# A change to a kernel

A Trainium2 kernel in raw Bass. Each change is traced through the code before it is run; then its result is given, and at the end why.

## The inputs

From the reference program:

~~~python
kernel_name = 'mk_adj_preln_d1_adj_r2_7eca2c'
_drawn_inputs = setup_inputs
def setup_inputs(seed: int=0):
    np.random.seed(seed)
    _w = jnp.asarray
    def _rec_inputs():
        import jax
        import jax.numpy as jnp
        _gk = jax.random.key(seed)
        x = -0.0002928 + 1 * jax.random.normal(jax.random.fold_in(_gk, 1), (8, 1024, 256), jnp.float32)
        _a = jax.random.bernoulli(jax.random.fold_in(_gk, 2), 0.00390625, (1024, 1024))
        _af = _a.astype(jnp.float32)
        adj = _af
        return (x, adj)
    x, adj = _rec_inputs()
    def _L0_gnn_setup():
        import jax, jax.numpy as jnp
        import numpy as np
        B, N, D, H = (4, 1024, 256, 8)
        HD = D // H
        key = jax.random.key(seed)
        ks = jax.random.split(key, 10)
        x = jax.random.normal(ks[0], (B, N, D), dtype=jnp.float32)
        adj = (jax.random.uniform(ks[1], (N, N)) < 0.1).astype(jnp.float32)
        s = 1.0 / np.sqrt(D)
        Wq = jax.random.normal(ks[2], (D, D), dtype=jnp.float32) * s
        Wk = jax.random.normal(ks[3], (D, D), dtype=jnp.float32) * s
        Wv = jax.random.normal(ks[4], (D, D), dtype=jnp.float32) * s
        Wo = jax.random.normal(ks[5], (D, D), dtype=jnp.float32) * s
        bq = jnp.zeros((D,), jnp.float32)
        bk = jnp.zeros((D,), jnp.float32)
        bv = jnp.zeros((D,), jnp.float32)
        bo = jnp.zeros((D,), jnp.float32)
        return {'x': x, 'adj': adj, 'Wq': Wq, 'bq': bq, 'Wk': Wk, 'bk': bk, 'Wv': Wv, 'bv': bv, 'Wo': Wo, 'bo': bo}
    _L0_gnn_all = _L0_gnn_setup()
    _L0_gnn_in = {k: v for k, v in _L0_gnn_all.items() if k in ('Wq', 'bq', 'Wk', 'bk', 'Wv', 'bv', 'Wo', 'bo')}
    del _L0_gnn_all
    return {'x': x, 'adj': adj, 'L0_gnn_Wq': _L0_gnn_in['Wq'], 'L0_gnn_bq': _L0_gnn_in['bq'], 'L0_gnn_Wk': _L0_gnn_in['Wk'], 'L0_gnn_bk': _L0_gnn_in['bk'], 'L0_gnn_Wv': _L0_gnn_in['Wv'], 'L0_gnn_bv': _L0_gnn_in['bv'], 'L0_gnn_Wo': _L0_gnn_in['Wo'], 'L0_gnn_bo': _L0_gnn_in['bo']}
def setup_inputs(seed=0):
    import zlib
    import numpy as np
    out = dict(_drawn_inputs(seed))
    spreads = {'L0_gnn_bq': (0.0, 0.664),
     'L0_gnn_bk': (0.0, 0.8),
     'L0_gnn_bv': (0.0, 0.1),
     'L0_gnn_bo': (0.0, 0.1)}
    factors = {}
    for name, (base, spread) in spreads.items():
        noise = np.random.default_rng([zlib.crc32(name.encode()), seed]).standard_normal(out[name].shape)
        drawn = base * np.exp(spread * noise) if base else spread * noise
        out[name] = jnp.asarray(drawn.astype(out[name].dtype))
    for name, factor in factors.items():
        out[name] = (out[name] * factor).astype(out[name].dtype)
    return out
~~~

## The kernel

This version passes the check below.

~~~python
from contextlib import ExitStack
import concourse.bass as bass
from concourse import mybir
F32 = mybir.dt.float32
F32R = mybir.dt.float32r
ALU = mybir.AluOpType
ACT = mybir.ActivationFunctionType
P = 128
DMA = 16
def graph_attention(nc, x, adj, Wq, bq, Wk, bk, Wv, bv, Wo, bo, out):
    B, N, D = x.shape
    HD = 32
    HG = P // HD
    G = D // P
    TILES = N // P
    QH = 512
    HALVES = N // QH
    QT = QH // P
    CHUNKS = G * HALVES
    CU = HG * QT
    U = CHUNKS * CU
    QUARTERS = N // 256
    AHEAD = 3
    RING = AHEAD + 1
    SCALE = -float(HD) ** -0.5
    REP = 4 * HG * DMA
    PREP = [("q", 1, 0, 0), ("k", (1, 0), 4, 0), ("v", (1, 0), 5, 0), ("v", (1, 1), 6, 0), ("k", (1, 1), 8, 0),
            ("q", 2, 14, 0), ("q", 3, 30, 0),
            ("h", 0, 32, 1), ("h", 1, 33, 1), ("h", 2, 40, 1), ("h", 3, 41, 1),
            ("k", (0, 0), 42, 1), ("v", (0, 0), 43, 1), ("v", (0, 1), 44, 1), ("k", (0, 1), 46, 1),
            ("o", (0, 0), 49, 0), ("o", (0, 1), 50, 0), ("q", 0, 52, 1),
            ("o", (1, 0), U, 0), ("o", (1, 1), U, 0)]
    FIRST = [("h", 0), ("h", 1), ("h", 2), ("h", 3), ("k", (0, 0)), ("k", (0, 1)),
             ("v", (0, 0)), ("v", (0, 1)), ("q", 0)]
    STATS_AT = {18: 0, 20: 1, 35: 2, 37: 3}
    NTH = {"h": {q: q + 1 for q in range(QUARTERS)},
           "qk": {("k", (0, 0)): 1, ("k", (0, 1)): 2, ("q", 0): 3, ("q", 1): 4, ("k", (1, 0)): 5, ("k", (1, 1)): 6,
                  ("q", 2): 7, ("q", 3): 8},
           "v": {(0, 0): 1, (0, 1): 2, (1, 0): 3, (1, 1): 4},
           "o": {(0, 0): 1, (0, 1): 2, (1, 0): 3, (1, 1): 4}}
    OPERANDS_FOR_CHUNK = [3, 4, 7, 8]
    def nth(b, what, arg):
        if what in "qk":
            return 8 * b + NTH["qk"][(what, arg)]
        return 4 * b + NTH[what][arg]
    def prep_at(s, last):
        return [(w, a, n) for w, a, at, n in PREP if at == s and not (last and n)]
    def wait_for(eng, semaphore, count, apart=False):
        if isinstance(count, int) and count <= 0:
            return
        eng.wait_ge(semaphore, count)
        if apart:
            eng.sem_inc(wait_passed, 1)
    with ExitStack() as ctx:
        def sb(name, shape, dt=F32):
            return ctx.enter_context(nc.sbuf_tensor(name, shape, dt))
        def ps(name, shape):
            return ctx.enter_context(nc.psum_tensor(name, shape, F32))
        def sem(name):
            return ctx.enter_context(nc.semaphore(name))
        mask = sb("mask", [P, TILES, N])
        k4 = [sb(f"k4_{g}", [P, HG, N], F32R) for g in range(G)]
        q4 = [sb(f"q4_{i}", [P, HG, QH], F32R) for i in range(2)]
        split_hi = sb("split_hi", [P, QH], F32R)
        split_lo = sb("split_lo", [P, QH], F32R)
        v_sb = [sb(f"v_{g}", [P, TILES, P]) for g in range(G)]
        ring = sb("ring", [P, RING, N])
        probs_t = sb("probs_t", [P, HG, TILES, QH])
        xh = sb("xh", [P, 2, 2, D])
        h_t = sb("h_t", [P, G, N])
        attn_t = sb("attn_t", [P, HALVES + 1, QH])
        res = sb("res", [P, 2, 2, D])
        wq_sb, wk_sb, wv_sb, wo_sb = (sb(n, [P, G, D]) for n in ("wq_sb", "wk_sb", "wv_sb", "wo_sb"))
        bq_sb, bk_sb = sb("bq_sb", [P, G]), sb("bk_sb", [P, G])
        bv_sb, bo_sb = sb("bv_sb", [P, D]), sb("bo_sb", [P, D])
        ident = sb("ident", [P, P])
        rowmin, rowsum, rowinv = (sb(n, [P, RING]) for n in ("rowmin", "rowsum", "rowinv"))
        stats = sb("stats", [P, 2, 6])
        moments = sb("moments", [P, 2, 2])
        var_eps, rstd, minus_half = (sb(n, [P, 2]) for n in ("var_eps", "rstd", "minus_half"))
        scores = [ps(f"scores_{i}", [P, N]) for i in range(2)]
        block_t = [ps(f"block_t_{i}", [P, QT * P]) for i in range(2)]
        attn = ps("attn", [P, QH])
        prep = ps("prep", [P, QH])
        adj_loaded = [sem(f"adj_loaded_{i}") for i in range(TILES)]
        wk_loaded, wq_loaded, wv_loaded, wo_loaded = (sem(f"w{n}_loaded") for n in "kqvo")
        biases_loaded = sem("biases_loaded")
        x_loaded = [sem(f"x_loaded_{i}") for i in range(2)]
        res_loaded = [sem(f"res_loaded_{i}") for i in range(2)]
        y_stored = [sem(f"y_stored_{i}") for i in range(2)]
        ident_zeroed, ident_ready = sem("ident_zeroed"), sem("ident_ready")
        half_ready, mask_ready, wq_scaled = sem("half_ready"), sem("mask_ready"), sem("wq_scaled")
        bn_done, aggr_done, var_ready, rstd_ready = (sem(n) for n in ("bn_done", "aggr_done", "var_ready", "rstd_ready"))
        xn_ready = sem("xn_ready")
        product = {"h": sem("h_product"), "qk": sem("qk_product"), "v": sem("v_product"), "o": sem("o_product")}
        h_ready, hi_ready, split_ready, v_ready, y_ready = (
            sem(n) for n in ("h_ready", "hi_ready", "split_ready", "v_ready", "y_ready"))
        spread_done = sem("spread_done")
        res_biased = sem("res_biased")
        scores_ready = sem("scores_ready")
        masked_ready = sem("masked_ready")
        exp_ready = sem("exp_ready")
        inv_ready = sem("inv_ready")
        probs_ready = sem("probs_ready")
        block_ready = [sem(f"block_ready_{i}") for i in range(2)]
        block_taken = [sem(f"block_taken_{i}") for i in range(2)]
        half_used = [sem(f"half_used_{i}") for i in range(2)]
        attn_taken = sem("attn_taken")
        wait_passed = sem("wait_passed")
        def unit(u):
            return u // (HALVES * CU), u // CU % HALVES, u // QT % HG, u % QT
        def quarter_view(t, b, q):
            return t[b, q * 256:(q + 1) * 256, :].rearrange("(t p) d -> p t d", p=P)
        block = ctx.enter_context(nc.Block())
        @block.sync
        def _(sp):
            def spread(b, what, arg):
                wait_for(sp, split_ready, nth(b, what, arg), apart=True)
                back = CU * (arg - 1) if what == "q" else HALVES * CU * (arg[0] - 1)
                wait_for(sp, scores_ready, U * b + back, apart=True)
                for j in range(HG):
                    for r in range(4):
                        if what == "k":
                            part = (split_hi, split_hi, split_lo, split_lo)[r]
                            dst = k4[arg[0]][r * HD:(r + 1) * HD, j, arg[1] * QH:(arg[1] + 1) * QH]
                        else:
                            part = (split_hi, split_lo)[r % 2]
                            dst = q4[arg % 2][r * HD:(r + 1) * HD, j, :]
                        sp.dma_start(dst.bitcast(F32), part[j * HD:(j + 1) * HD, :].bitcast(F32)).then_inc(spread_done, DMA)
            def load_x(b, q):
                sp.dma_start(xh[:, q % 2, :, :], quarter_view(x, b, q)).then_inc(x_loaded[q % 2], DMA)
            def load_res(b, half):
                for p in range(2):
                    wait_for(sp, y_stored[p], DMA * (2 * b + half), apart=True)
                    sp.dma_start(res[:, p, :, :], quarter_view(x, b, 2 * half + p)).then_inc(res_loaded[p], DMA)
            def store_y(b, half):
                for p in range(2):
                    wait_for(sp, y_ready, nth(b, "o", (half, p)), apart=True)
                    sp.dma_start(quarter_view(out, b, 2 * half + p), res[:, p, :, :]).then_inc(y_stored[p], DMA)
            load_x(0, 0)
            load_x(0, 1)
            for v, t in ((bq, bq_sb), (bk, bk_sb)):
                sp.dma_start(t[:, :], v.rearrange("(g p) -> p g", p=P),
                             allow_slow_non_contiguous=True).then_inc(biases_loaded, DMA)
            for v, t in ((bv, bv_sb), (bo, bo_sb)):
                sp.dma_start(t[:, :], v.partition_broadcast(P)).then_inc(biases_loaded, DMA)
            for q in (2, 3):
                wait_for(sp, product["h"], nth(0, "h", q - 2), apart=True)
                load_x(0, q)
            for what, arg in FIRST:
                if what in "qk":
                    spread(0, what, arg)
            def batch(b, last):
                spread(b, "q", 1)
                spread(b, "k", (1, 0))
                spread(b, "k", (1, 1))
                if not last:
                    wait_for(sp, product["h"], nth(b, "h", QUARTERS - 1), apart=True)
                    load_x(b + 1, 0)
                    load_x(b + 1, 1)
                spread(b, "q", 2)
                load_res(b, 0)
                spread(b, "q", 3)
                if not last:
                    for q in (2, 3):
                        wait_for(sp, product["h"], nth(b + 1, "h", q - 2), apart=True)
                        load_x(b + 1, q)
                    spread(b + 1, "k", (0, 0))
                    spread(b + 1, "k", (0, 1))
                store_y(b, 0)
                load_res(b, 1)
                if not last:
                    spread(b + 1, "q", 0)
                store_y(b, 1)
            batch(0, False)
            with sp.Fori(1, B - 1) as b:
                batch(b, False)
            batch(B - 1, True)
            for p in range(2):
                sp.wait_ge(y_stored[p], DMA * 2 * B)
        @block.tensor
        def _(pe):
            def prep_product(b, what, arg):
                if what == "h":
                    wait_for(pe, xn_ready, nth(b, "h", arg))
                    for c in range(G):
                        for t in range(2):
                            mm = pe.transpose(prep[:, (2 * c + t) * P:(2 * c + t + 1) * P],
                                              xh[:, arg % 2, t, c * P:(c + 1) * P], ident[:, :])
                    mm.then_inc(product["h"], 1)
                elif what in "qk":
                    g, half = divmod(arg, HALVES) if what == "q" else arg
                    w = wq_sb if what == "q" else wk_sb
                    for c in range(G):
                        mm = pe.matmul(prep[:, :], w[:, c, g * P:(g + 1) * P], h_t[:, c, half * QH:(half + 1) * QH],
                                       start=(c == 0), stop=(c == G - 1))
                    mm.then_inc(product["qk"], 1)
                elif what == "v":
                    g, half = arg
                    for t in range(QT):
                        at = half * QH + t * P
                        for c in range(G):
                            mm = pe.matmul(prep[:, t * P:(t + 1) * P], h_t[:, c, at:at + P],
                                           wv_sb[:, c, g * P:(g + 1) * P], start=(c == 0), stop=(c == G - 1))
                    mm.then_inc(product["v"], 1)
                else:
                    half, pair = arg
                    wait_for(pe, attn_taken, CHUNKS * b + HALVES + half + 1)
                    for t in range(2):
                        at = (2 * pair + t) * P
                        for g in range(G):
                            mm = pe.matmul(prep[:, t * D:(t + 1) * D], attn_t[:, half if g == 0 else HALVES, at:at + P],
                                           wo_sb[:, g, :], start=(g == 0), stop=(g == G - 1))
                    mm.then_inc(product["o"], 1)
            def prep_bank_free(b, what, arg):
                free = {"h": h_ready, "q": split_ready, "k": split_ready, "v": v_ready, "o": y_ready}[what]
                wait_for(pe, free, nth(b, what, arg))
            def score(b, u):
                g, half, j, qt = unit(u)
                if u % CU == 0:
                    wait_for(pe, spread_done, REP * (8 * b + OPERANDS_FOR_CHUNK[u // CU]))
                wait_for(pe, masked_ready, U * b + u - 1)
                for n in range(N // QH):
                    mm = pe.matmul(scores[u % 2][:, n * QH:(n + 1) * QH], q4[half][:, j, qt * P:(qt + 1) * P],
                                   k4[g][:, j, n * QH:(n + 1) * QH], start=True, stop=True)
                mm.then_inc(scores_ready, 1)
            def transposes(b, u):
                wait_for(pe, probs_ready, U * b + u + 1)
                for i in range(2):
                    wait_for(pe, block_taken[i], U * b + u)
                    for t in range(QT):
                        at = (i * QT + t) * P
                        mm = pe.transpose(block_t[i][:, t * P:(t + 1) * P], ring[:, u % RING, at:at + P], ident[:, :])
                    mm.then_inc(block_ready[i], 1)
            def attend(b, c):
                for i in range(2):
                    wait_for(pe, block_taken[i], U * b + CU * (c + 1))
                wait_for(pe, v_ready, nth(b, "v", (c // HALVES, 1)))
                wait_for(pe, attn_taken, CHUNKS * b + c)
                for kt in range(TILES):
                    for j in range(HG):
                        mm = pe.matmul(attn[j * HD:(j + 1) * HD, :], v_sb[c // HALVES][:, kt, j * HD:(j + 1) * HD],
                                       probs_t[:, j, kt, :], start=(kt == 0), stop=(kt == TILES - 1))
                    if kt % QT == QT - 1:
                        mm.then_inc(half_used[kt // QT], 1)
            pe.wait_ge(ident_ready, 1)
            for n, (what, arg) in enumerate(FIRST):
                if n > 0:
                    prep_bank_free(0, *FIRST[n - 1])
                if (what, arg) == ("k", (0, 0)):
                    pe.wait_ge(wk_loaded, DMA)
                if (what, arg) == ("v", (0, 0)):
                    pe.wait_ge(wv_loaded, DMA)
                if (what, arg) == ("q", 0):
                    pe.wait_ge(wq_scaled, 1)
                prep_product(0, what, arg)
            pe.wait_ge(wo_loaded, DMA)
            for u in range(AHEAD):
                score(0, u)
            def batch(b, last):
                before = None
                for s in range(U):
                    if s + AHEAD < U:
                        score(b, s + AHEAD)
                    elif s < U - 1 and not last:
                        score(b + 1, s + AHEAD - U)
                    for what, arg, n in prep_at(s, last):
                        if before is None:
                            prep_bank_free(b, "q", 0)
                            wait_for(pe, y_ready, 4 * b)
                        else:
                            prep_bank_free(*before)
                        before = (b + n, what, arg)
                        prep_product(*before)
                    if s % CU == 0 and s > 0:
                        attend(b, s // CU - 1)
                    transposes(b, s)
                if not last:
                    score(b + 1, AHEAD - 1)
                attend(b, CHUNKS - 1)
                for what, arg, n in prep_at(U, last):
                    prep_bank_free(*before)
                    before = (b, what, arg)
                    prep_product(*before)
            batch(0, False)
            with pe.Fori(1, B - 1) as b:
                batch(b, False)
            batch(B - 1, True)
        @block.vector
        def _(dve):
            def moments_of(b, q):
                wait_for(dve, x_loaded[q % 2], DMA * (2 * b + q // 2 + 1))
                for t in range(2):
                    bn = dve.bn_stats(stats[:, t, :], xh[:, q % 2, t, :])
                bn.then_inc(bn_done, 1)
                wait_for(dve, bn_done, nth(b, "h", q), apart=True)
                for t in range(2):
                    aggr = dve.bn_aggr(moments[:, t, :], stats[:, t, :])
                aggr.then_inc(aggr_done, 1)
                wait_for(dve, aggr_done, nth(b, "h", q))
                dve.tensor_scalar(var_eps[:, :], moments[:, :, 1], 1e-5, None, ALU.add).then_inc(var_ready, 1)
            def normalise_x(b, q):
                wait_for(dve, rstd_ready, nth(b, "h", q))
                for t in range(2):
                    ts = dve.tensor_scalar(xh[:, q % 2, t, :], xh[:, q % 2, t, :], moments[:, t, 0:1], rstd[:, t:t + 1],
                                           ALU.subtract, ALU.mult)
                ts.then_inc(xn_ready, 1)
            def prep_out(b, what, arg):
                if what in "qk":
                    g = arg // HALVES if what == "q" else arg[0]
                    wait_for(dve, hi_ready, nth(b, what, arg))
                    dve.scalar_tensor_tensor(out=split_lo[:, :], in0=prep[:, :],
                                             scalar=(bq_sb if what == "q" else bk_sb)[:, g:g + 1],
                                             in1=split_hi[:, :].bitcast(F32),
                                             op0=ALU.add, op1=ALU.subtract).then_inc(split_ready, 1)
                elif what == "v":
                    g, half = arg
                    wait_for(dve, product["v"], nth(b, what, arg))
                    wait_for(dve, half_used[1], CHUNKS * b + HALVES * (g - 1))
                    bias = bv_sb[:, g * P:(g + 1) * P].unsqueeze(1).broadcast_to([P, QT, P])
                    dve.tensor_tensor(v_sb[g][:, half * QT:(half + 1) * QT, :],
                                      prep[:, :].rearrange("p (t n) -> p t n", n=P), bias, ALU.add).then_inc(v_ready, 1)
                elif what == "o":
                    half, pair = arg
                    wait_for(dve, product["o"], nth(b, what, arg))
                    wait_for(dve, res_biased, nth(b, what, arg))
                    dve.tensor_tensor(res[:, pair, :, :], prep[:, :].rearrange("p (t n) -> p t n", n=D),
                                      res[:, pair, :, :], ALU.add).then_inc(y_ready, 1)
            def mask_and_min(b, u):
                g, half, j, qt = unit(u)
                dve.wait_ge(mask_ready, half * QT + qt + 1)
                wait_for(dve, block_ready[1], U * b + u + 1 - RING)
                wait_for(dve, scores_ready, U * b + u + 1, apart=True)
                slot = u % RING
                dve.tensor_tensor_reduce(ring[:, slot, :], scores[u % 2][:, :], mask[:, half * QT + qt, :], 1.0, 3.4e38,
                                         ALU.add, ALU.min, rowmin[:, slot:slot + 1]).then_inc(masked_ready, 1)
            def invert_sum(b, u):
                wait_for(dve, exp_ready, U * b + u + 1)
                slot = u % RING
                dve.reciprocal(rowinv[:, slot:slot + 1], rowsum[:, slot:slot + 1]).then_inc(inv_ready, 1)
            def take_block(b, u):
                g, half, j, qt = unit(u)
                wait_for(dve, block_ready[0], U * b + u + 1)
                if u % CU == 0:
                    wait_for(dve, half_used[0], CHUNKS * b + u // CU)
                dve.tensor_copy(probs_t[:, j, 0:QT, qt * P:(qt + 1) * P],
                                block_t[0][:, :].rearrange("p (t n) -> p t n", n=P)).then_inc(block_taken[0], 1)
            for q in range(QUARTERS):
                moments_of(0, q)
                normalise_x(0, q)
            dve.wait_ge(wq_loaded, DMA)
            dve.wait_ge(biases_loaded, 4 * DMA)
            dve.tensor_scalar(bq_sb[:, :], bq_sb[:, :], SCALE, None, ALU.mult)
            dve.tensor_scalar(wq_sb[:, :, :], wq_sb[:, :, :], SCALE, None, ALU.mult).then_inc(wq_scaled, 1)
            dve.wait_ge(wq_scaled, 1)
            for what, arg in FIRST:
                prep_out(0, what, arg)
            for u in range(AHEAD):
                mask_and_min(0, u)
            for u in range(AHEAD - 1):
                invert_sum(0, u)
            def batch(b, last):
                for s in range(U):
                    if s == U - 1:
                        take_block(b, s)
                    if s + AHEAD < U:
                        mask_and_min(b, s + AHEAD)
                    elif not last:
                        mask_and_min(b + 1, s + AHEAD - U)
                    if s < U - 1:
                        take_block(b, s)
                    if s + AHEAD - 1 < U:
                        invert_sum(b, s + AHEAD - 1)
                    elif not last:
                        invert_sum(b + 1, s + AHEAD - 1 - U)
                    for what, arg, n in prep_at(s, last):
                        prep_out(b + n, what, arg)
                    if not last:
                        if s in STATS_AT:
                            moments_of(b + 1, STATS_AT[s])
                        if s - 1 in STATS_AT:
                            normalise_x(b + 1, STATS_AT[s - 1])
                for what, arg, n in prep_at(U, last):
                    prep_out(b, what, arg)
            batch(0, False)
            with dve.Fori(1, B - 1) as b:
                batch(b, False)
            batch(B - 1, True)
        @block.scalar
        def _(act):
            def prep_out(b, what, arg):
                if what == "h":
                    wait_for(act, product["h"], nth(b, what, arg))
                    act.activation(h_t[:, :, arg * 256:(arg + 1) * 256], prep[:, :].rearrange("p (c n) -> p c n", c=G),
                                   ACT.Relu).then_inc(h_ready, 1)
                elif what in "qk":
                    g = arg // HALVES if what == "q" else arg[0]
                    wait_for(act, product["qk"], nth(b, what, arg))
                    wait_for(act, spread_done, REP * (nth(b, what, arg) - 1))
                    act.activation(split_hi[:, :], prep[:, :], ACT.Identity,
                                   bias=(bq_sb if what == "q" else bk_sb)[:, g:g + 1]).then_inc(hi_ready, 1)
            def exponential(b, u):
                wait_for(act, masked_ready, U * b + u + 1)
                slot = u % RING
                act.activation(ring[:, slot, :], ring[:, slot, :], ACT.Exp, bias=rowmin[:, slot:slot + 1], scale=-1.0,
                               accum_out=rowsum[:, slot:slot + 1]).then_inc(exp_ready, 1)
            def take_block(b, u):
                g, half, j, qt = unit(u)
                wait_for(act, block_ready[1], U * b + u + 1)
                if u % CU == 0:
                    wait_for(act, half_used[1], CHUNKS * b + u // CU)
                act.copy(probs_t[:, j, QT:TILES, qt * P:(qt + 1) * P],
                         block_t[1][:, :].rearrange("p (t n) -> p t n", n=P)).then_inc(block_taken[1], 1)
            def take_attn(b, c):
                wait_for(act, half_used[1], CHUNKS * b + c + 1)
                act.copy(attn_t[:, min(c, HALVES), :], attn[:, :]).then_inc(attn_taken, 1)
            for i in range(TILES):
                act.dma_start(mask[:, i, :], adj[i * P:(i + 1) * P, :]).then_inc(adj_loaded[i], DMA)
            for n, (what, arg) in enumerate(FIRST):
                if n == QUARTERS:
                    act.wait_ge(biases_loaded, 4 * DMA)
                    act.wait_ge(wq_scaled, 1)
                prep_out(0, what, arg)
            for u in range(AHEAD):
                exponential(0, u)
            def batch(b, last):
                for s in range(U):
                    busy = s % CU == 0 or prep_at(s, last)
                    if not busy:
                        take_block(b, s)
                    if s + AHEAD < U:
                        exponential(b, s + AHEAD)
                    elif not last:
                        exponential(b + 1, s + AHEAD - U)
                    for what, arg, n in prep_at(s, last):
                        prep_out(b + n, what, arg)
                    if s % CU == 0 and s > 0:
                        take_attn(b, s // CU - 1)
                    if busy:
                        take_block(b, s)
                take_attn(b, CHUNKS - 1)
            batch(0, False)
            with act.Fori(1, B - 1) as b:
                batch(b, False)
            batch(B - 1, True)
        @block.gpsimd
        def _(pool):
            def root(b, q):
                wait_for(pool, var_ready, nth(b, "h", q))
                pool.tensor_tensor(rstd[:, :], var_eps[:, :], minus_half[:, :], ALU.pow).then_inc(rstd_ready, 1)
            def divide(b, u):
                wait_for(pool, inv_ready, U * b + u + 1, apart=True)
                slot = u % RING
                pool.tensor_scalar(ring[:, slot, :], ring[:, slot, :], rowinv[:, slot:slot + 1], 1.0,
                                   ALU.mult, ALU.mult).then_inc(probs_ready, 1)
            def bias_res(b, half):
                for p in range(2):
                    wait_for(pool, res_loaded[p], DMA * (2 * b + half + 1))
                    bias = bo_sb[:, :].unsqueeze(1).broadcast_to([P, 2, D])
                    pool.tensor_tensor(res[:, p, :, :], res[:, p, :, :], bias, ALU.add).then_inc(res_biased, 1)
            for w, t, loaded in ((Wk, wk_sb, wk_loaded), (Wq, wq_sb, wq_loaded), (Wv, wv_sb, wv_loaded),
                                 (Wo, wo_sb, wo_loaded)):
                pool.dma_start(t[:, :, :], w.rearrange("(c p) n -> p c n", p=P)).then_inc(loaded, DMA)
            pool.memset(minus_half[:, :], -0.5).then_inc(half_ready, 1)
            pool.memset(ident[:, :], 0.0).then_inc(ident_zeroed, 1)
            pool.wait_ge(ident_zeroed, 1)
            pool.affine_select(out=ident[:, :], in_=ident[:, :], compare_op=ALU.not_equal, fill=1.0, base=0,
                               pattern=[[-1, P]], channel_multiplier=1).then_inc(ident_ready, 1)
            pool.wait_ge(half_ready, 1)
            for q in range(QUARTERS):
                root(0, q)
            for i in range(TILES):
                pool.wait_ge(adj_loaded[i], DMA)
                pool.tensor_scalar(mask[:, i, :], mask[:, i, :], -1.0, -1e9, ALU.add, ALU.mult).then_inc(mask_ready, 1)
            pool.wait_ge(biases_loaded, 4 * DMA)
            def batch(b, last):
                for u in range(U):
                    divide(b, u)
                    at = u - AHEAD + 1
                    if at in STATS_AT and not last:
                        root(b + 1, STATS_AT[at])
                    if u in (3 * CU - 6, U - 6):
                        bias_res(b, u // (3 * CU))
            batch(0, False)
            with pool.Fori(1, B - 1) as b:
                batch(b, False)
            batch(B - 1, True)
_INS = ["x", "adj", "L0_gnn_Wq", "L0_gnn_bq", "L0_gnn_Wk", "L0_gnn_bk", "L0_gnn_Wv", "L0_gnn_bv", "L0_gnn_Wo", "L0_gnn_bo"]
def kernel(**inputs):
    import numpy as _np
    import concourse.bacc as _bacc
    from concourse import mybir as _mybir
    from concourse.bass_utils import run_bass_kernel_spmd as _run
    nc = _bacc.Bacc("TRN2", target_bir_lowering=False, num_devices=1)
    arrays, args = {}, []
    for name in _INS:
        a = _np.ascontiguousarray(inputs[name])
        arrays[f"in_{name}_dram"] = a
        args.append(nc.dram_tensor(f"in_{name}_dram", a.shape, _mybir.dt.from_np(a.dtype), kind="ExternalInput").ap())
    shape = arrays["in_x_dram"].shape
    args.append(nc.dram_tensor("out_0_dram", shape, _mybir.dt.float32, kind="ExternalOutput").ap())
    graph_attention(nc, *args)
    r = _run(nc, [arrays], core_ids=[0])
    return r.results[0]["out_0_dram"]
~~~

## The check

Each version is built for the chip and then run in the instruction-level simulator with its race detector on. The run must end, and the outputs must be finite and agree with the reference within bounds. A version can fail by a data race, a semaphore race, a deadlock, NaN or inf, wrong values, a read of memory that it has not written, or a refusal by the build. The simulator fills memory that was never written with NaN and refuses most reads of bytes that still belong to an earlier tile. The race detector takes semaphore waits and drains, with what follows from them, as order. Queue order serves between TensorE's matmuls and transposes, except in the row-tile case below; on another engine it does not order a compute instruction's write after an earlier compute instruction's read, whatever the distance. It also counts as data races, when nothing orders them, two engines on one PSUM bank and 32-partition quadrant, reads included; two matmuls from different row tiles of one tiling mode into one bank and quadrant; and two Pool instructions in which different Q7 cores both read or both write the same 16 partitions, the cores being counted from each operand's start partition. A wait on an engine's compute instruction covers its earlier compute instructions. Most reads of SBUF or PSUM bytes last written under another tensor's name are refused, padding included.

## Change 1, to the kernel above

~~~diff
--- before.py
+++ after.py
@@ -20,22 +20,24 @@
     CU = HG * QT
     U = CHUNKS * CU
     QUARTERS = N // 256
-    AHEAD = 3
-    RING = AHEAD + 1
+    AHEAD = 5
+    RING = 8
+    HEADS = U // QT
     SCALE = -float(HD) ** -0.5
     REP = 4 * HG * DMA
-    PREP = [("q", 1, 0, 0), ("k", (1, 0), 4, 0), ("v", (1, 0), 5, 0), ("v", (1, 1), 6, 0), ("k", (1, 1), 8, 0),
-            ("q", 2, 14, 0), ("q", 3, 30, 0),
-            ("h", 0, 32, 1), ("h", 1, 33, 1), ("h", 2, 40, 1), ("h", 3, 41, 1),
-            ("k", (0, 0), 42, 1), ("v", (0, 0), 43, 1), ("v", (0, 1), 44, 1), ("k", (0, 1), 46, 1),
-            ("o", (0, 0), 49, 0), ("o", (0, 1), 50, 0), ("q", 0, 52, 1),
-            ("o", (1, 0), U, 0), ("o", (1, 1), U, 0)]
+    PREP = [("q", 1, 0, 0), ("s", 3, 4, -1), ("o", (1, 0), 6, -1), ("o", (1, 1), 8, -1),
+            ("v", (1, 0), 9, 0), ("k", (1, 0), 10, 0), ("v", (1, 1), 12, 0), ("k", (1, 1), 14, 0),
+            ("q", 2, 18, 0), ("s", 0, 20, 0), ("q", 3, 31, 0),
+            ("h", 0, 33, 1), ("h", 1, 34, 1), ("s", 1, 36, 0), ("h", 2, 41, 1), ("h", 3, 42, 1),
+            ("k", (0, 0), 44, 1), ("v", (0, 0), 45, 1), ("v", (0, 1), 46, 1), ("k", (0, 1), 48, 1),
+            ("q", 0, 52, 1), ("s", 2, 53, 0), ("o", (0, 0), 55, 0), ("o", (0, 1), 57, 0)]
     FIRST = [("h", 0), ("h", 1), ("h", 2), ("h", 3), ("k", (0, 0)), ("k", (0, 1)),
              ("v", (0, 0)), ("v", (0, 1)), ("q", 0)]
-    STATS_AT = {18: 0, 20: 1, 35: 2, 37: 3}
+    STATS_AT = {22: 0, 24: 1, 36: 2, 38: 3}
     NTH = {"h": {q: q + 1 for q in range(QUARTERS)},
            "qk": {("k", (0, 0)): 1, ("k", (0, 1)): 2, ("q", 0): 3, ("q", 1): 4, ("k", (1, 0)): 5, ("k", (1, 1)): 6,
                   ("q", 2): 7, ("q", 3): 8},
+           "s": {c: c + 1 for c in range(CHUNKS)},
            "v": {(0, 0): 1, (0, 1): 2, (1, 0): 3, (1, 1): 4},
            "o": {(0, 0): 1, (0, 1): 2, (1, 0): 3, (1, 1): 4}}
     OPERANDS_FOR_CHUNK = [3, 4, 7, 8]
@@ -43,8 +45,9 @@
         if what in "qk":
             return 8 * b + NTH["qk"][(what, arg)]
         return 4 * b + NTH[what][arg]
-    def prep_at(s, last):
-        return [(w, a, n) for w, a, at, n in PREP if at == s and not (last and n)]
+    def prep_at(s, first, last):
+        return [(w, a, n) for w, a, at, n in PREP if at == s and not (first and n < 0 or last and n > 0)]
+    AFTER = [(w, a) for w, a, _, n in PREP if n < 0]
     def wait_for(eng, semaphore, count, apart=False):
         if isinstance(count, int) and count <= 0:
             return
@@ -65,7 +68,9 @@
         split_lo = sb("split_lo", [P, QH], F32R)
         v_sb = [sb(f"v_{g}", [P, TILES, P]) for g in range(G)]
         ring = sb("ring", [P, RING, N])
-        probs_t = sb("probs_t", [P, HG, TILES, QH])
+        probs_t = sb("probs_t", [P, 2, TILES, QH])
+        parts_sb = sb("parts_sb", [P, HG, QH])
+        adder = sb("adder", [P, HD])
         xh = sb("xh", [P, 2, 2, D])
         h_t = sb("h_t", [P, G, N])
         attn_t = sb("attn_t", [P, HALVES + 1, QH])
@@ -80,7 +85,7 @@
         var_eps, rstd, minus_half = (sb(n, [P, 2]) for n in ("var_eps", "rstd", "minus_half"))
         scores = [ps(f"scores_{i}", [P, N]) for i in range(2)]
         block_t = [ps(f"block_t_{i}", [P, QT * P]) for i in range(2)]
-        attn = ps("attn", [P, QH])
+        parts = ps("parts", [P, QH])
         prep = ps("prep", [P, QH])
         adj_loaded = [sem(f"adj_loaded_{i}") for i in range(TILES)]
         wk_loaded, wq_loaded, wv_loaded, wo_loaded = (sem(f"w{n}_loaded") for n in "kqvo")
@@ -89,10 +94,12 @@
         res_loaded = [sem(f"res_loaded_{i}") for i in range(2)]
         y_stored = [sem(f"y_stored_{i}") for i in range(2)]
         ident_zeroed, ident_ready = sem("ident_zeroed"), sem("ident_ready")
+        adder_ready = sem("adder_ready")
         half_ready, mask_ready, wq_scaled = sem("half_ready"), sem("mask_ready"), sem("wq_scaled")
         bn_done, aggr_done, var_ready, rstd_ready = (sem(n) for n in ("bn_done", "aggr_done", "var_ready", "rstd_ready"))
         xn_ready = sem("xn_ready")
-        product = {"h": sem("h_product"), "qk": sem("qk_product"), "v": sem("v_product"), "o": sem("o_product")}
+        product = {"h": sem("h_product"), "qk": sem("qk_product"), "v": sem("v_product"), "o": sem("o_product"),
+                   "s": sem("s_product")}
         h_ready, hi_ready, split_ready, v_ready, y_ready = (
             sem(n) for n in ("h_ready", "hi_ready", "split_ready", "v_ready", "y_ready"))
         spread_done = sem("spread_done")
@@ -105,7 +112,8 @@
         block_ready = [sem(f"block_ready_{i}") for i in range(2)]
         block_taken = [sem(f"block_taken_{i}") for i in range(2)]
         half_used = [sem(f"half_used_{i}") for i in range(2)]
-        attn_taken = sem("attn_taken")
+        parts_taken = sem("parts_taken")
+        attn_ready = sem("attn_ready")
         wait_passed = sem("wait_passed")
         def unit(u):
             return u // (HALVES * CU), u // CU % HALVES, u // QT % HG, u % QT
@@ -150,8 +158,11 @@
             for what, arg in FIRST:
                 if what in "qk":
                     spread(0, what, arg)
-            def batch(b, last):
+            def batch(b, first=False, last=False):
                 spread(b, "q", 1)
+                if not first:
+                    store_y(b - 1, 1)
+                load_res(b, 0)
                 spread(b, "k", (1, 0))
                 spread(b, "k", (1, 1))
                 if not last:
@@ -159,7 +170,6 @@
                     load_x(b + 1, 0)
                     load_x(b + 1, 1)
                 spread(b, "q", 2)
-                load_res(b, 0)
                 spread(b, "q", 3)
                 if not last:
                     for q in (2, 3):
@@ -167,15 +177,14 @@
                         load_x(b + 1, q)
                     spread(b + 1, "k", (0, 0))
                     spread(b + 1, "k", (0, 1))
+                    spread(b + 1, "q", 0)
                 store_y(b, 0)
                 load_res(b, 1)
-                if not last:
-                    spread(b + 1, "q", 0)
-                store_y(b, 1)
-            batch(0, False)
+            batch(0, first=True)
             with sp.Fori(1, B - 1) as b:
-                batch(b, False)
-            batch(B - 1, True)
+                batch(b)
+            batch(B - 1, last=True)
+            store_y(B - 1, 1)
             for p in range(2):
                 sp.wait_ge(y_stored[p], DMA * 2 * B)
         @block.tensor
@@ -203,9 +212,14 @@
                             mm = pe.matmul(prep[:, t * P:(t + 1) * P], h_t[:, c, at:at + P],
                                            wv_sb[:, c, g * P:(g + 1) * P], start=(c == 0), stop=(c == G - 1))
                     mm.then_inc(product["v"], 1)
+                elif what == "s":
+                    wait_for(pe, parts_taken, HEADS * b + HG * (arg + 1))
+                    for j in range(HG):
+                        mm = pe.matmul(prep[j * HD:(j + 1) * HD, :], adder[:, :], parts_sb[:, j, :], start=True, stop=True)
+                    mm.then_inc(product["s"], 1)
                 else:
                     half, pair = arg
-                    wait_for(pe, attn_taken, CHUNKS * b + HALVES + half + 1)
+                    wait_for(pe, attn_ready, nth(b, "s", HALVES + half))
                     for t in range(2):
                         at = (2 * pair + t) * P
                         for g in range(G):
@@ -213,7 +227,8 @@
                                            wo_sb[:, g, :], start=(g == 0), stop=(g == G - 1))
                     mm.then_inc(product["o"], 1)
             def prep_bank_free(b, what, arg):
-                free = {"h": h_ready, "q": split_ready, "k": split_ready, "v": v_ready, "o": y_ready}[what]
+                free = {"h": h_ready, "q": split_ready, "k": split_ready, "v": v_ready, "o": y_ready,
+                        "s": attn_ready}[what]
                 wait_for(pe, free, nth(b, what, arg))
             def score(b, u):
                 g, half, j, qt = unit(u)
@@ -232,17 +247,16 @@
                         at = (i * QT + t) * P
                         mm = pe.transpose(block_t[i][:, t * P:(t + 1) * P], ring[:, u % RING, at:at + P], ident[:, :])
                     mm.then_inc(block_ready[i], 1)
-            def attend(b, c):
-                for i in range(2):
-                    wait_for(pe, block_taken[i], U * b + CU * (c + 1))
-                wait_for(pe, v_ready, nth(b, "v", (c // HALVES, 1)))
-                wait_for(pe, attn_taken, CHUNKS * b + c)
-                for kt in range(TILES):
-                    for j in range(HG):
-                        mm = pe.matmul(attn[j * HD:(j + 1) * HD, :], v_sb[c // HALVES][:, kt, j * HD:(j + 1) * HD],
-                                       probs_t[:, j, kt, :], start=(kt == 0), stop=(kt == TILES - 1))
-                    if kt % QT == QT - 1:
-                        mm.then_inc(half_used[kt // QT], 1)
+            def attend(b, n, i):
+                g, half, j, _ = unit(QT * n)
+                wait_for(pe, block_taken[i], U * b + QT * (n + 1))
+                if i == 0:
+                    wait_for(pe, v_ready, nth(b, "v", (g, 1)))
+                    wait_for(pe, parts_taken, HEADS * b + n)
+                for t in range(QT):
+                    mm = pe.matmul(parts[t * HD:(t + 1) * HD, :], v_sb[g][:, i * QT + t, j * HD:(j + 1) * HD],
+                                   probs_t[:, j % 2, i * QT + t, :], start=(i == 0), stop=(i == 1))
+                mm.then_inc(half_used[i], 1)
             pe.wait_ge(ident_ready, 1)
             for n, (what, arg) in enumerate(FIRST):
                 if n > 0:
@@ -255,37 +269,37 @@
                     pe.wait_ge(wq_scaled, 1)
                 prep_product(0, what, arg)
             pe.wait_ge(wo_loaded, DMA)
+            pe.wait_ge(adder_ready, 1)
             for u in range(AHEAD):
                 score(0, u)
-            def batch(b, last):
-                before = None
+            def prep_next(before, b, what, arg):
+                prep_bank_free(*before)
+                prep_product(b, what, arg)
+                return b, what, arg
+            def batch(b, first=False, last=False):
+                before = (0, *FIRST[-1]) if first else (b - 1, "o", (0, 1))
                 for s in range(U):
                     if s + AHEAD < U:
                         score(b, s + AHEAD)
-                    elif s < U - 1 and not last:
+                    elif not last:
                         score(b + 1, s + AHEAD - U)
-                    for what, arg, n in prep_at(s, last):
-                        if before is None:
-                            prep_bank_free(b, "q", 0)
-                            wait_for(pe, y_ready, 4 * b)
-                        else:
-                            prep_bank_free(*before)
-                        before = (b + n, what, arg)
-                        prep_product(*before)
-                    if s % CU == 0 and s > 0:
-                        attend(b, s // CU - 1)
+                    for what, arg, n in prep_at(s, first, last):
+                        before = prep_next(before, b + n, what, arg)
+                    if s % QT in (1, 2):
+                        if s > QT:
+                            attend(b, s // QT - 1, s % QT - 1)
+                        elif not first:
+                            attend(b - 1, HEADS - 1, s % QT - 1)
                     transposes(b, s)
-                if not last:
-                    score(b + 1, AHEAD - 1)
-                attend(b, CHUNKS - 1)
-                for what, arg, n in prep_at(U, last):
-                    prep_bank_free(*before)
-                    before = (b, what, arg)
-                    prep_product(*before)
-            batch(0, False)
+            batch(0, first=True)
             with pe.Fori(1, B - 1) as b:
-                batch(b, False)
-            batch(B - 1, True)
+                batch(b)
+            batch(B - 1, last=True)
+            attend(B - 1, HEADS - 1, 0)
+            attend(B - 1, HEADS - 1, 1)
+            before = (B - 1, "o", (0, 1))
+            for what, arg in AFTER:
+                before = prep_next(before, B - 1, what, arg)
         @block.vector
         def _(dve):
             def moments_of(b, q):
@@ -316,7 +330,7 @@
                 elif what == "v":
                     g, half = arg
                     wait_for(dve, product["v"], nth(b, what, arg))
-                    wait_for(dve, half_used[1], CHUNKS * b + HALVES * (g - 1))
+                    wait_for(dve, half_used[1], HEADS * b + HEADS // G * (g - 1))
                     bias = bv_sb[:, g * P:(g + 1) * P].unsqueeze(1).broadcast_to([P, QT, P])
                     dve.tensor_tensor(v_sb[g][:, half * QT:(half + 1) * QT, :],
                                       prep[:, :].rearrange("p (t n) -> p t n", n=P), bias, ALU.add).then_inc(v_ready, 1)
@@ -341,9 +355,9 @@
             def take_block(b, u):
                 g, half, j, qt = unit(u)
                 wait_for(dve, block_ready[0], U * b + u + 1)
-                if u % CU == 0:
-                    wait_for(dve, half_used[0], CHUNKS * b + u // CU)
-                dve.tensor_copy(probs_t[:, j, 0:QT, qt * P:(qt + 1) * P],
+                if u % QT == 0:
+                    wait_for(dve, half_used[0], HEADS * b + u // QT - 1)
+                dve.tensor_copy(probs_t[:, j % 2, 0:QT, qt * P:(qt + 1) * P],
                                 block_t[0][:, :].rearrange("p (t n) -> p t n", n=P)).then_inc(block_taken[0], 1)
             for q in range(QUARTERS):
                 moments_of(0, q)
@@ -359,33 +373,30 @@
                 mask_and_min(0, u)
             for u in range(AHEAD - 1):
                 invert_sum(0, u)
-            def batch(b, last):
+            def batch(b, first=False, last=False):
                 for s in range(U):
-                    if s == U - 1:
-                        take_block(b, s)
                     if s + AHEAD < U:
                         mask_and_min(b, s + AHEAD)
                     elif not last:
                         mask_and_min(b + 1, s + AHEAD - U)
-                    if s < U - 1:
-                        take_block(b, s)
+                    take_block(b, s)
                     if s + AHEAD - 1 < U:
                         invert_sum(b, s + AHEAD - 1)
                     elif not last:
                         invert_sum(b + 1, s + AHEAD - 1 - U)
-                    for what, arg, n in prep_at(s, last):
+                    for what, arg, n in prep_at(s, first, last):
                         prep_out(b + n, what, arg)
                     if not last:
                         if s in STATS_AT:
                             moments_of(b + 1, STATS_AT[s])
                         if s - 1 in STATS_AT:
                             normalise_x(b + 1, STATS_AT[s - 1])
-                for what, arg, n in prep_at(U, last):
-                    prep_out(b, what, arg)
-            batch(0, False)
+            batch(0, first=True)
             with dve.Fori(1, B - 1) as b:
-                batch(b, False)
-            batch(B - 1, True)
+                batch(b)
+            batch(B - 1, last=True)
+            for what, arg in AFTER:
+                prep_out(B - 1, what, arg)
         @block.scalar
         def _(act):
             def prep_out(b, what, arg):
@@ -399,6 +410,9 @@
                     wait_for(act, spread_done, REP * (nth(b, what, arg) - 1))
                     act.activation(split_hi[:, :], prep[:, :], ACT.Identity,
                                    bias=(bq_sb if what == "q" else bk_sb)[:, g:g + 1]).then_inc(hi_ready, 1)
+                elif what == "s":
+                    wait_for(act, product["s"], nth(b, what, arg))
+                    act.copy(attn_t[:, min(arg, HALVES), :], prep[:, :]).then_inc(attn_ready, 1)
             def exponential(b, u):
                 wait_for(act, masked_ready, U * b + u + 1)
                 slot = u % RING
@@ -407,13 +421,15 @@
             def take_block(b, u):
                 g, half, j, qt = unit(u)
                 wait_for(act, block_ready[1], U * b + u + 1)
-                if u % CU == 0:
-                    wait_for(act, half_used[1], CHUNKS * b + u // CU)
-                act.copy(probs_t[:, j, QT:TILES, qt * P:(qt + 1) * P],
+                if u % QT == 0:
+                    wait_for(act, half_used[1], HEADS * b + u // QT - 1)
+                act.copy(probs_t[:, j % 2, QT:TILES, qt * P:(qt + 1) * P],
                          block_t[1][:, :].rearrange("p (t n) -> p t n", n=P)).then_inc(block_taken[1], 1)
-            def take_attn(b, c):
-                wait_for(act, half_used[1], CHUNKS * b + c + 1)
-                act.copy(attn_t[:, min(c, HALVES), :], attn[:, :]).then_inc(attn_taken, 1)
+            def take_parts(b, n):
+                wait_for(act, half_used[1], HEADS * b + n + 1)
+                if n % HG == 0:
+                    wait_for(act, product["s"], CHUNKS * b + n // HG)
+                act.copy(parts_sb[:, n % HG, :], parts[:, :]).then_inc(parts_taken, 1)
             for i in range(TILES):
                 act.dma_start(mask[:, i, :], adj[i * P:(i + 1) * P, :]).then_inc(adj_loaded[i], DMA)
             for n, (what, arg) in enumerate(FIRST):
@@ -423,26 +439,31 @@
                 prep_out(0, what, arg)
             for u in range(AHEAD):
                 exponential(0, u)
-            def batch(b, last):
+            def batch(b, first=False, last=False):
                 for s in range(U):
-                    busy = s % CU == 0 or prep_at(s, last)
+                    busy = prep_at(s, first, last)
                     if not busy:
                         take_block(b, s)
                     if s + AHEAD < U:
                         exponential(b, s + AHEAD)
                     elif not last:
                         exponential(b + 1, s + AHEAD - U)
-                    for what, arg, n in prep_at(s, last):
+                    for what, arg, n in busy:
                         prep_out(b + n, what, arg)
-                    if s % CU == 0 and s > 0:
-                        take_attn(b, s // CU - 1)
                     if busy:
                         take_block(b, s)
-                take_attn(b, CHUNKS - 1)
-            batch(0, False)
+                    if s % QT == 2:
+                        if s > QT:
+                            take_parts(b, s // QT - 1)
+                        elif not first:
+                            take_parts(b - 1, HEADS - 1)
+            batch(0, first=True)
             with act.Fori(1, B - 1) as b:
-                batch(b, False)
-            batch(B - 1, True)
+                batch(b)
+            batch(B - 1, last=True)
+            take_parts(B - 1, HEADS - 1)
+            for what, arg in AFTER:
+                prep_out(B - 1, what, arg)
         @block.gpsimd
         def _(pool):
             def root(b, q):
@@ -466,6 +487,11 @@
             pool.wait_ge(ident_zeroed, 1)
             pool.affine_select(out=ident[:, :], in_=ident[:, :], compare_op=ALU.not_equal, fill=1.0, base=0,
                                pattern=[[-1, P]], channel_multiplier=1).then_inc(ident_ready, 1)
+            pool.wait_ge(ident_ready, 1)
+            for t in range(HG):
+                add = pool.tensor_copy(adder[t * HD:(t + 1) * HD, :], ident[t * HD:(t + 1) * HD, t * HD:(t + 1) * HD])
+            add.then_inc(adder_ready, 1)
+            pool.wait_ge(adder_ready, 1)
             pool.wait_ge(half_ready, 1)
             for q in range(QUARTERS):
                 root(0, q)
@@ -473,18 +499,21 @@
                 pool.wait_ge(adj_loaded[i], DMA)
                 pool.tensor_scalar(mask[:, i, :], mask[:, i, :], -1.0, -1e9, ALU.add, ALU.mult).then_inc(mask_ready, 1)
             pool.wait_ge(biases_loaded, 4 * DMA)
-            def batch(b, last):
+            def batch(b, first=False, last=False):
                 for u in range(U):
                     divide(b, u)
                     at = u - AHEAD + 1
                     if at in STATS_AT and not last:
                         root(b + 1, STATS_AT[at])
-                    if u in (3 * CU - 6, U - 6):
-                        bias_res(b, u // (3 * CU))
-            batch(0, False)
+                    if u == QT and not first:
+                        bias_res(b - 1, 1)
+                    if u == CU + QT:
+                        bias_res(b, 0)
+            batch(0, first=True)
             with pool.Fori(1, B - 1) as b:
-                batch(b, False)
-            batch(B - 1, True)
+                batch(b)
+            batch(B - 1, last=True)
+            bias_res(B - 1, 1)
 _INS = ["x", "adj", "L0_gnn_Wq", "L0_gnn_bq", "L0_gnn_Wk", "L0_gnn_bk", "L0_gnn_Wv", "L0_gnn_bv", "L0_gnn_Wo", "L0_gnn_bo"]
 def kernel(**inputs):
     import numpy as _np
~~~

### Trace

1. The diff, hunk by hunk.
 - Constants: `AHEAD` 3→5, `RING` 4→8, new `HEADS`, a new `PREP` order with "s" entries and delay -1, shifted `STATS_AT`.
 - `prep_at` gains `first`; `AFTER` lists the delayed entries.
 - SBUF: `probs_t` shrinks to two head slots; `parts_sb` and `adder` are new.
 - PSUM: `attn` becomes `parts`.
 - Semaphores: `adder_ready`, `s_product`, `parts_taken` and `attn_ready` are added, `attn_taken` removed.
 - SP: `store_y(b-1,1)` and `load_res(b,0)` move to the batch start; the spread of q0 comes before `store_y(b,0)`.
 - PE: "s" product, per-head `attend(b,n,i)`, all look-ahead scores inside the loop, a tail.
 - DVE and ACT: new waits in `take_block`; ACT gains `take_parts` and the "s" copy; tails.
 - Pool: `adder` copies, moved `bias_res`.

2. Constants and space. QT=4, CU=16, U=64, CHUNKS=4, HEADS=16. Bytes per partition: `probs_t` falls from 65536 to 32768, `ring` grows by 16384, `parts_sb` adds 8192, `adder` 128, the three row arrays 48. The total falls. PSUM is 4+2+1+1=8 banks, as before.

3. Does the split product compute the same sum? `parts[t * HD:(t + 1) * HD, :]` gets key tile t at i=0 with `start=(i == 0)` and tile 4+t at i=1. Each t is its own quadrant, and the PSUM page of the Trainium skill says `first_mm` clears only the quadrants written, so the four groups stay independent. Scores, transposes and preps issued in between use other banks. `adder[t*32+d, d]` is 1, so `adder` against `parts_sb[:, j, :]` sums the four t blocks into quadrant j of `prep`. All operands have K=128, so these are column tiles in one row tile. The result matches head j's 32 rows.

4. Who writes `adder`? Four Pool copies of the diagonal blocks of `ident`, starting at 0, 32, 64, 96. Counted from the start partition, core 0 reads partitions 32-47, which core 2 handled in `affine_select`. Is that unordered? `pool.wait_ge(ident_ready, 1)` stands between. The four copies touch disjoint partitions, and `pool.wait_ge(adder_ready, 1)` precedes the next Pool arithmetic; by the check's rule it covers the earlier three. PE waits `adder_ready` before any "s".

5. `probs_t` slot reuse. Head n uses slot n%2. At u=4n, `take_block` waits `half_used[i]` at 16b+n-1, which means heads through n-2 are finished. For b=0, n=2 it waits 1, head 0; for b=1, u=0 it waits 15, head 14, whose last attend is at s=62 of the batch before. `attend(n,i)` waits `block_taken[i]` at 64b+4(n+1), so all four row blocks are in place. Each half has its own engine and semaphore.

6. `parts` and `parts_sb`. `attend(b,n,0)` waits `parts_taken` 16b+n, so ACT has copied head n-1 before the bank is overwritten. `take_parts` waits `half_used[1]` 16b+n+1, so no bank collision. `parts_sb` is reused at n%4==0 behind `product["s"]` 4b+n//4: n=4 (ACT s=22) needs chunk 0's product (PE s=20); n=12 (s=54) needs chunk 2's (s=53); n=0 (s=6) needs the previous batch's chunk 3 (s=4). Conversely "s" waits `parts_taken`: chunk 0 needs 4, supplied at s=18; chunk 1 at 34 for s=36; chunk 2 at 50 for 53; chunk 3 at s=2 for s=4. No cycle.

7. `attn_t` slot 2 holds chunk 2, then chunk 3. Can chunk 3's copy hit before the output product for half 0 has read it? That copy waits the "s" product for chunk 3, which follows `("o", (0, 1), 57, 0)` on PE, and the wait covers earlier PE work. The output products of half 1 run at s=6 and 8 of the next batch; slot 1 is rewritten at 36 and slot 2 at 53. Their wait, `attn_ready` at nth "s" HALVES+half, is 4b+3 or 4b+4, the right chunk.

8. The `prep` bank order. PE, DVE and ACT all follow `prep_at`. `before` starts at q0 in the first batch and at `(b - 1, "o", (0, 1))` otherwise, which is indeed the last entry at s=57. Counts stay monotone: "o" (0,0),(0,1),(1,0),(1,1); "s" 0,1,2,3; "v" and "qk" in `NTH` order. `prep_bank_free` knows "s" through `attn_ready`. DVE's `prep_out` ignores "s" and ACT's ignores "o".

9. Ring and look-ahead. `mask_and_min(u)` waits `block_ready[1]` for u-8, which is the last reader of that slot; at step s it covers u=s+5, needing transposes through s-3. Row statistics follow the same slots: the transposed unit implies its divide and exponential are done. `score(s+5)` waits `masked_ready` s+4, the mask of s+3, made at DVE step s-2 ahead of its `take_block`. At s=63 PE scores unit 4 of the next batch before transposing 63, so dropping DVE's special order at U-1 makes no cycle.

10. Operands. Unit 16 is scored at s=11 and needs count 4 (q1, prep 0). Unit 32 at s=27 needs 7 (q2, prep 18). Unit 48 at s=43 needs 8 (q3, prep 31). The next batch's unit 0 at s=59 needs 3 (q0, prep 52). Overwrites: q0 waits scores 64b+48, with unit 47 scored at s=42; q2 waits 64b+16; q3 waits 64b+32. Spread m+1 cannot start before spread m is counted, through ACT's `spread_done` wait.

11. SP blocking. After q1, `store_y(b-1,1)` waits for outputs at s=6 and 8. Those need `bias_res(b-1,1)`, in Pool after divide 4, which needs `load_res(b-1,1)` at SP's previous batch end, after outputs at s=55 and 57. None needs a later SP command. K10 (prep 10) then spreads well before s=27. `bias_res(b,0)` at u=20 needs `load_res(b,0)`, which follows the s=8 output; Pool holds back only transposes 21 onward. `y_stored` 32b before the reload is two stores per slot per batch.

12. v, h and statistics. v(1,·) at s=9 waits `half_used[1]` 16b, attended by s=2; v(0,·) at 45 waits 16b+8, attended by s=34. `h_t` is rewritten from s=33, after q3's read at 31. Pool's root for 22 comes after divide 26, whose inverse DVE makes at s=22 before `moments_of`. `moments` is reused at s=24 after normalise at 23: is that write-after-read ordered? The `bn_done` wait is on a later DVE instruction than normalise, so it covers it. `stats` is covered by `aggr_done`.

13. Tails. After the last batch PE attends head 15, then runs `AFTER`: s3, o(1,0), o(1,1). ACT runs `take_parts` first, then the copy; DVE adds; Pool runs `bias_res(B-1,1)`; SP stores. Each has its partner, and `y_stored` ends at 32B. In the first batch nonpositive waits are skipped, and the delayed work is excluded on every engine.

14. Weighing: no fault remains. The riskiest new access is ACT's copy of `parts` beside the next head's matmuls, closed by `wait_for(pe, parts_taken, HEADS * b + n)`. The forecast is a pass, with residual risk in the many moved waits.

Verdict before the run: it passes the check (chance of passing: 87 in 100).

### Result

The version passed the check.

## Why change 1 passed

A near version failed with a data race:

~~~text
RaceCondition: Serialization hazard (Pool instruction with Q7 core 0 reading SBUF partitions 32-47 then Pool instruction with Q7 core 2 reading SBUF partitions 32-47): the earlier instruction is Pool instruction #14 and engine Pool is only synchronized with Pool instructions through #12 when the current instruction issues; two Q7 cores both reading, or both writing, the same 16 SBUF partitions at the same time can corrupt data and hang the Pool engine (seen on trn2 hardware). Make the Pool engine wait for the earlier instruction's completion before it issues the current one.
Earlier instruction:
[cut]
~~~

From that version to this one:

~~~diff
--- before.py
+++ after.py
@@ -492,4 +492,5 @@
                 add = pool.tensor_copy(adder[t * HD:(t + 1) * HD, :], ident[t * HD:(t + 1) * HD, t * HD:(t + 1) * HD])
             add.then_inc(adder_ready, 1)
+            pool.wait_ge(adder_ready, 1)
             pool.wait_ge(half_ready, 1)
             for q in range(QUARTERS):
~~~

The easiest place to break is the group of Pool copies that builds `adder`. For t=1 the operand `ident[t * HD:(t + 1) * HD, t * HD:(t + 1) * HD]` starts at partition 32, so core 0 reads partitions 32-47. An operand starting at 0 has those partitions read by core 2.

The deciding rule comes from the check and the message: two Pool instructions in which different cores both read the same 16 partitions need a completion wait or an explicit drain between them. It applies even though the tensors differ.

The near version lacks the second `pool.wait_ge(adder_ready, 1)`. Its `pool.wait_ge(half_ready, 1)` only waits for an earlier memset, and `root` waits for DVE's `var_ready`. The message has Pool synchronized only through #12, with core 0 reading 32-47 in #14. That is the t=1 copy. The later instruction is not printed; it is likely `root`'s `pool.tensor_tensor(rstd[:, :], var_eps[:, :], minus_half[:, :], ALU.pow)`, the next Pool arithmetic with operands at partition 0.

In the passing version the added wait is met by the last copy's increment, and by the check's rule it covers the earlier copies. On the other side, `pool.wait_ge(ident_ready, 1)` separates the copies from `affine_select`.

The trace in hindsight. The forecast was right. Step 4 decided it: it counted core 0 on partitions 32-47 and core 2 in the full-height operation, and named both waits. The near version's failure confirms that the second is needed.

The recount of space, head slots, `half_used`, `parts_taken` and ring distances agrees with the code. Step 14 ranked the `parts` copy as the riskiest access; step 4 had nevertheless closed the hazard that the near version hit. The pass settles the residual doubt about moved waits for the simulator run only; no chip run is shown.

To carry over. When Pool instructions are added whose operands start at a partition other than 0, count the Q7 cores from each start and check for a Pool completion wait or an explicit drain on both sides, even where neighbouring instructions touch different tensors.
